# Fused block: two attentions, experts, state-space mixer, patch merge, feed-forward

A Trainium2 kernel in raw Bass, and a series of changes to it. Each change is traced through the code, then its result is given.

The kernel works through `B = 32` sequences in `NG = 8` groups of `G = 4`, and every engine runs its own `Fori(0, NG)` loop over the groups. The sync engine loads `X`, `C`, `MT`, `MB` and `LT` for a group once the seven normalisations of the previous group are counted on `xn_ready`, and later stores `X6`. The tensor engine writes eight PSUM banks, which the vector and scalar engines read out into SBUF buffers, while the GPSIMD engine does elementwise work in SBUF. Order between engines comes only from semaphores: `sem(name, n)` records how many increments a group adds, and `at(s, c)` gives `g * n + c`, so counts keep rising from group to group.

## The inputs

The reference program's inputs, by name, type and shape:

~~~text
x: float32 [32, 128, 128]
ctx_2048: float32 [32, 128, 256]
mask_BxS2_fk1: float32 [32, 128]
mask_BxS2_if0: int32 [32, 128]
L0_attn_w_qkv: float32 [8, 16, 48]
L0_attn_w_proj: float32 [8, 16, 16]
L0_attn_b_proj: float32 [128]
L0_xattn_W_src: float32 [256, 256]
L0_xattn_b_src: float32 [256]
L0_xattn_W_tgt: float32 [128, 128]
L0_xattn_b_tgt: float32 [128]
L0_xattn_W_out: float32 [128, 256]
L0_xattn_b_out: float32 [128]
L0_ffn_gate_W: float32 [128, 8]
L0_ffn_gate_b: float32 [8]
L0_ffn_W1: float32 [8, 128, 256]
L0_ffn_b1: float32 [8, 256]
L0_ffn_W2: float32 [8, 256, 128]
L0_ffn_b2: float32 [8, 128]
L0_ffn_ln_gamma: float32 [128]
L0_ffn_ln_beta: float32 [128]
L1_attn_W_in: float32 [548, 128]
L1_attn_conv_w: float32 [288, 4]
L1_attn_conv_b: float32 [288]
L1_attn_dt_bias: float32 [4]
L1_attn_A_log: float32 [4]
L1_attn_D: float32 [4]
L1_attn_norm_w: float32 [256]
L1_attn_W_out: float32 [128, 256]
L1_xattn_W_in: float32 [128, 128]
L1_xattn_b_in: float32 [128]
L1_xattn_g_res: float32 [128]
L1_xattn_g_init: float32 [256]
L1_ffn_U1: float32 [128, 32]
L1_ffn_V1: float32 [32, 512]
L1_ffn_b1: float32 [512]
L1_ffn_U2: float32 [512, 32]
L1_ffn_V2: float32 [32, 128]
L1_ffn_b2: float32 [128]
~~~

## The kernel

This version passes the check below. Parts that the changes do not touch are left out, as marked.

~~~python
from contextlib import ExitStack
import numpy as np
import concourse.bass as bass
from concourse import mybir
F32 = mybir.dt.float32
BF16 = mybir.dt.bfloat16
I32 = mybir.dt.int32
U32 = mybir.dt.uint32
ACT = mybir.ActivationFunctionType
ALU = mybir.AluOpType
AX = mybir.AxisListType
B, S, D, DC = 32, 128, 128, 256
G = 4
NG = B // G
GT = G * S
Q = 32
H0, D0 = 16, 8
H1, D1 = 8, 16
E, HID = 8, 256
EC = HID // 128
DI, NS, HM, HP = 256, 16, 4, 64
TAPS = 4
FF, RANK = 512, 32
LN_EPS = 1e-5
PATCH_EPS = 1e-3
BIG = 1e30
W_COLS = [("q0", 4 * 128), ("k0", 4 * 128), ("v0", 128), ("proj", 128),
# ... lines 28 to 30 left out
P_COLS = [("bk1", 2), ("bq1", 2), ("b1", E * EC), ("cw", 3 * TAPS), ("cb", 3), ("bff1", 4),
          ("normw", 2), ("gres", 1)]
R_COLS = [("bproj", 128), ("bv1", 128), ("bout", 128), ("gateb", E), ("gamma", 128), ("beta", 128),
          ("dtb", HM), ("alog", HM), ("dskip", HM), ("bin", 128), ("ginit", 128), ("bff2", 128)]
def places(cols):
    at, out = 0, {}
    for name, n in cols:
        out[name] = (at, at + n)
        at += n
    return out, at
W_AT, W_N = places(W_COLS)
P_AT, P_N = places(P_COLS)
R_AT, R_N = places(R_COLS)
def build(nc, x, ctx_in, mask, m_t, l_t, w_in, w_p, w_r, w_b2, w_v1, w_v2, out):
# ... lines 45 to 48 left out
    with stack:
        def sb(name, shape, dt=F32):
            return stack.enter_context(nc.sbuf_tensor(name, shape, dt))
        per = {}
        def sem(name, n=1):
            s = stack.enter_context(nc.semaphore(name))
            per[name] = n
            by_sem.append((s, n))
            return s
        by_sem = []
        def counter(g):
            def at(s, c):
                n = [k for t, k in by_sem if t is s][0]
                return g * n + c
            return at
        bank = [stack.enter_context(nc.psum_tensor(f"bank{i}", [128, 512], F32)) for i in range(8)]
        W = sb("W", [128, W_N])
        WP = sb("WP", [128, P_N])
        WR = sb("WR", [128, R_N])
# ... lines 68 to 70 left out
        ident = sb("ident", [128, 128])
        tri = sb("tri", [128, 128])
        after = sb("after", [128, 128])
        tri_bf = sb("tri_bf", [128, 128], BF16)
# ... lines 75 to 87 left out
        winn = sb("winn", [128, 128])
        def w(name, k=None, n=128):
            a, b = W_AT[name]
            return W[:, a:b] if k is None else W[:, a + k * n:a + (k + 1) * n]
        def wp(name, k=0):
            return WP[:, P_AT[name][0] + k:P_AT[name][0] + k + 1]
        def wr(name):
            return WR[:, R_AT[name][0]:R_AT[name][1]]
        def over_g(row, n=128):
            return row.unsqueeze(1).broadcast_to([128, G, n])
        X = sb("X", [128, G, D])
        C = sb("C", [128, G, DC])
        MT = sb("MT", [128, G])
        LT = sb("LT", [128, G], I32)
        MB = sb("MB", [128, G, 128])
# ... lines 103 to 108 left out
        XN = sb("XN", [128, G, D])
        XT = sb("XT", [128, GT])
        QT = sb("QT", [128, 4, GT])
        KT = sb("KT", [128, 4, GT])
# ... lines 113 to 115 left out
        SM = sb("SM", [128, 2, 4, 128])
        PT = sb("PT", [128, 2, 4, 128])
        rs = sb("rs", [128, G, H0])
        AO = sb("AO", [128, G, D])
        AT = sb("AT", [128, GT])
        CT = sb("CT", [128, 2, GT])
# ... lines 122 to 127 left out
        XL = sb("XL", [128, G, D])
# ... lines 129 to 140 left out
        HS = sb("HS", [128, 3, GT])
# ... lines 142 to 165 left out
        R = QT[:].rearrange("p b (h t) -> p b h t", h=HM)
        EX = KT[:].rearrange("p b (h t) -> p b h t", h=HM)
        Gm = sb("Gm", [128, G, 128])
        M = sb("M", [128, G, HM, 128])
        Y = CT[:].rearrange("p k (b c) -> p (k b) c", c=DI)
# ... lines 171 to 174 left out
        YT = th[:, 0:2, :, :].rearrange("p k b t -> p k (b t)")
        X4 = sb("X4", [128, G, D])
        X4b = sb("X4b", [128, G, D])
        q6 = sb("q6", [128, G])
        lf = sb("lf", [128, G])
        bi = sb("bi", [128, G])
        bw = sb("bw", [128, G])
        OH = sb("OH", [128, G, 128], BF16)
# ... lines 183 to 192 left out
        HF = M[:].rearrange("p b h t -> p b (h t)")
        Qt = QT[0:RANK, 1, :]
        X6 = sb("X6", [128, G, D])
        once = stack.enter_context(nc.semaphore("weights_loaded"))
        const_pool = stack.enter_context(nc.semaphore("pool_constants"))
        const_vec = stack.enter_context(nc.semaphore("vector_constants"))
        const_act = stack.enter_context(nc.semaphore("scalar_constants"))
        x_loaded, c_loaded, m_loaded, l_loaded = (sem(n, 16) for n in ("x_loaded", "c_loaded", "m_loaded", "l_loaded"))
        mt_loaded = sem("mt_loaded", 16)
        stored = sem("stored", 16)
        NLN = 7
        bn_done, mv_ready, ve_ready, rstd_ready = (sem(n, NLN * k) for n, k in
                                                   (("bn_done", G), ("mv_ready", G), ("ve_ready", 1), ("rstd_ready", 1)))
        xn_ready = sem("xn_ready", NLN)
        xt_psum, xt_ready = sem("xt_psum", 6), sem("xt_ready", 6)
        xb_ready = sem("xb_ready", 6)
        q_psum, k_psum, q_ready, k_ready = (sem(n, 4) for n in ("q_psum", "k_psum", "q_ready", "k_ready"))
        v_psum, v_ready = sem("v_psum"), sem("v_ready")
        NJ = H0 + H1
# ... lines 212 to 228 left out
        y_norm, x3_ready = sem("y_norm", 2), sem("x3_ready")
        z_psum, xp_psum, xp_ready, dt_psum = sem("z_psum", 2), sem("xp_psum", 3), sem("xp_ready", 3), sem("dt_psum")
        tz_ready, sz_ready = sem("tz_ready", 2), sem("sz_ready", 2)
        conv_step, th_ready, xs_ready = sem("conv_step", 12), sem("th_ready", 3), sem("xs_ready", 4)
        xh_psum, xh_ready, xd_ready = sem("xh_psum", 2), sem("xh_ready", 2), sem("xd_ready")
        dt_step, dte_ready, dtw_ready, dtl_ready, dt_ready = (
            sem("dt_step", 7), sem("dte_ready"), sem("dtw_ready"), sem("dtl_ready"), sem("dt_ready"))
        dA_ready, r_ready, seg_psum, ex_ready = sem("dA_ready"), sem("r_ready", G), sem("seg_psum", G), sem("ex_ready", G)
        g_psum, gm_ready, m_ready, y_psum = sem("g_psum"), sem("gm_ready"), sem("m_ready", G), sem("y_psum", 2)
        y_step, yss_ready, yr_ready, yt_psum, yt_ready = (
            sem("y_step", 4), sem("yss_ready", G), sem("yr_ready", 2), sem("yt_psum", 2), sem("yt_ready", 2))
        mo_psum, x4_ready = sem("mo_psum"), sem("x4_ready")
        lf_ready, lf_copied, bi_step, ohj_ready, cs_psum, nb_psum, bnd_ready, plug_psum = (
            sem(n, k) for n, k in (("lf_ready", 1), ("lf_copied", 1), ("bi_step", 3), ("ohj_ready", 1), ("cs_psum", 1),
                                   ("nb_psum", 1), ("bnd_ready", 1), ("plug_psum", 1)))
        css_ready, cr_ready, cu_ready, dp_psum, dp_ready = (
            sem(n, k) for n, k in (("css_ready", G), ("cr_ready", 2), ("cu_ready", 1), ("dp_psum", 1), ("dp_ready", 1)))
        r6_step = sem("r6_step", 4)
        x5_psum, x5_ready = sem("x5_psum"), sem("x5_ready")
        p_psum, p_ready, hf_psum, hf_ready = sem("p_psum"), sem("p_ready"), sem("hf_psum", 4), sem("hf_ready", 4)
        qf_psum, qf_ready, x6_psum, x6_ready = sem("qf_psum"), sem("qf_ready"), sem("x6_psum"), sem("x6_ready")
        sel_ready = sem("sel_ready")
        LINKS = 7
        link_sem = sem("gate_link", LINKS)
        block = stack.enter_context(nc.Block())
        @block.sync
        def _(sp):
            for dst, src in ((W, w_in), (WP, w_p), (WR, w_r), (B2, w_b2), (V1w, w_v1), (V2w, w_v2)):
                sp.dma_start(dst[:], src).then_inc(once, 16)
            with sp.Fori(0, NG) as g:
                at = counter(g)
                sp.wait_ge(xn_ready, at(xn_ready, 1 - NLN + 6))
                sp.dma_start(X[:], x_t[:, bass.ds(g * G, G), :]).then_inc(x_loaded, 16)
                sp.dma_start(C[:], c_t[:, bass.ds(g * G, G), :]).then_inc(c_loaded, 16)
                sp.dma_start(MT[:], m_t[:, bass.ds(g * G, G)]).then_inc(mt_loaded, 16)
                sp.dma_start(MB[:], mask[bass.ds(g * G, G), :].unsqueeze(0).broadcast_to([128, G, S])
                             ).then_inc(m_loaded, 16)
                sp.dma_start(LT[:], l_t[:, bass.ds(g * G, G)]).then_inc(l_loaded, 16)
                sp.wait_ge(x6_ready, at(x6_ready, 1))
                sp.dma_start(o_t[:, bass.ds(g * G, G), :], X6[:]).then_inc(stored, 16)
            sp.wait_ge(stored, 16 * NG)
        @block.gpsimd
        def _(pool):
            pg = nc.gpsimd
            nconst = [0]
            def const(ins):
                nconst[0] += 1
                ins.then_inc(const_pool, 1)
                pool.wait_ge(const_pool, nconst[0])
            const(pg.memset(ones[:], 1.0))
            const(pg.memset(ones_bf[:], 1.0))
            const(pg.memset(halfneg[:], -0.5))
            const(pg.memset(eps[:], LN_EPS))
            const(pg.affine_select(out=ident[:], in_=ones[:], pattern=[[1, 128]], compare_op=ALU.is_equal,
                                   fill=0.0, base=0, channel_multiplier=-1))
            const(pg.affine_select(out=tri[:], in_=ones[:], pattern=[[1, 128]], compare_op=ALU.is_ge,
                                   fill=0.0, base=0, channel_multiplier=-1))
            const(pg.affine_select(out=tri_bf[:], in_=ones[:], pattern=[[1, 128]], compare_op=ALU.is_ge,
                                   fill=0.0, base=0, channel_multiplier=-1))
            const(pg.affine_select(out=after[:], in_=ones[:], pattern=[[-1, 128]], compare_op=ALU.is_gt,
                                   fill=0.0, base=0, channel_multiplier=1))
            const(pg.iota(iota_row[:], pattern=[[1, 128]], base=0, channel_multiplier=0,
                          allow_small_or_imprecise_dtypes=True))
            const(pg.iota(iota_part1[:], pattern=[[0, 1]], base=1, channel_multiplier=1,
                          allow_small_or_imprecise_dtypes=True))
            const(pg.iota(base[:], pattern=[[1, 128]], base=0, channel_multiplier=-1,
                          allow_small_or_imprecise_dtypes=True))
            const(pg.tensor_scalar(base[:], base[:], 0.0, None, ALU.max))
            const(pg.memset(decay[:], float(-np.expm1(-PATCH_EPS))))
            const(pg.tensor_tensor(base[:], decay[:], base[:], ALU.pow))
# ... lines 299 to 305 left out
            const(pg.memset(xp[:], 0.0))
            with pool.Fori(0, NG) as g:
                at = counter(g)
                def plus_eps(k):
                    pool.wait_ge(mv_ready, at(mv_ready, G * (k + 1)))
                    pg.tensor_tensor(vs[:], mv[:, :, 1], eps[:, 0:G], ALU.add).then_inc(ve_ready, 1)
                    pool.wait_ge(ve_ready, at(ve_ready, k + 1))
                    ins = pg.tensor_tensor(rstd[:], vs[:], halfneg[:, 0:G], ALU.pow)
                    return ins
                pool.wait_ge(x_loaded, at(x_loaded, 16))
                pg.tensor_tensor(xb[:], X[:], over_g(wr("bproj")), ALU.add).then_inc(xb_ready, 1)
                plus_eps(0).then_inc(rstd_ready, 1)
                pool.wait_ge(mt_loaded, at(mt_loaded, 16))
                pg.tensor_tensor(bm[:], over_g(wr("bv1")), MT[:].unsqueeze(2).broadcast_to([128, G, 128]), ALU.mult
                                 ).then_inc(bm_ready, 1)
                pool.wait_ge(x1_ready, at(x1_ready, 1))
                pg.tensor_tensor(X1b[:], X1[:], over_g(wr("bout")), ALU.add).then_inc(xb_ready, 1)
                plus_eps(1).then_inc(rstd_ready, 1)
                pool.wait_ge(css_ready, at(css_ready, G))
# ... lines 325 to 327 left out
                pool.wait_ge(x2_ready, at(x2_ready, 1))
                pg.tensor_tensor(X2b[:], X2[:], over_g(wr("beta")), ALU.add).then_inc(xb_ready, 1)
                plus_eps(2).then_inc(rstd_ready, 1)
                plus_eps(3).then_inc(rstd_ready, 1)
                plus_eps(4).then_inc(rstd_ready, 1)
                pool.wait_ge(dA_ready, at(dA_ready, 1))
                for b in range(G):
                    pg.tensor_tensor(R[:, b, :, :], tri[:, :].unsqueeze(1).broadcast_to([128, HM, 128]),
                                     dA[:, b, :].unsqueeze(2).broadcast_to([128, HM, 128]),
                                     ALU.mult).then_inc(r_ready, 1)
# ... lines 338 to 347 left out
                pool.wait_ge(x4_ready, at(x4_ready, 1))
                pg.tensor_tensor(X4b[:], X4[:], over_g(wr("bin")), ALU.add).then_inc(xb_ready, 1)
                plus_eps(5).then_inc(r6_step, 1)
                pool.wait_ge(r6_step, at(r6_step, 1))
# ... lines 352 to 356 left out
                pool.wait_ge(r6_step, at(r6_step, 4))
                pg.tensor_tensor(q6[:], q6[:], halfneg[:, 0:G], ALU.pow).then_inc(xb_ready, 1)
                pool.wait_ge(xb_ready, at(xb_ready, 5))
                pg.tensor_tensor(rstd[:], rstd[:], q6[:], ALU.mult).then_inc(rstd_ready, 1)
                pool.wait_ge(x5_ready, at(x5_ready, 1))
                pg.tensor_tensor(X5b[:], X5[:], over_g(wr("bff2")), ALU.add).then_inc(xb_ready, 1)
                plus_eps(6).then_inc(rstd_ready, 1)
        @block.scalar
        def _(act):
            ac = nc.scalar
            act.wait_ge(once, 96)
            ac.activation(neg_a[:], wr("alog"), ACT.Exp).then_inc(const_act, 1)
            with act.Fori(0, NG) as g:
                at = counter(g)
                def copy_xt(k, src):
                    act.wait_ge(xt_psum, at(xt_psum, k + 1))
                    ac.copy(XT[:], src[:, :]).then_inc(xt_ready, 1)
                def exps(j0, n, scale):
                    for j in range(j0, j0 + n):
                        act.wait_ge(pt_psum, at(pt_psum, j + 1))
                        if j - j0 >= 2:
                            act.wait_ge(pv_done, at(pv_done, j - 1))
                        ac.activation(PT[:, j % 2, :, :], bank[5 + j % 2][:, :], ACT.Exp,
                                      scale=scale).then_inc(pt_ready, 1)
# ... lines 381 to 446 left out
                for k in range(4):
                    act.wait_ge(hf_psum, at(hf_psum, k + 1))
                    ac.activation(HF[:, k, :], bank[3 + k][:, :], ACT.Gelu_apprx_tanh,
                                  bias=wp("bff1", k)).then_inc(hf_ready, 1)
        @block.vector
        def _(dve):
# ... lines 453 to 462 left out
            with dve.Fori(0, NG) as g:
                at = counter(g)
                links, carried = [0], [0]
                def link(ins):
                    links[0] += 1
                    ins.then_inc(link_sem, 1)
                    dve.wait_ge(link_sem, at(link_sem, links[0]))
                def carry():
                    carried[0] += 1
                    v.memset(mark[:, carried[0]:carried[0] + 1], 0.0)
                def norm(k, src, dst):
                    for b in range(G):
                        v.bn_stats(bst[:, b, :], src[:, b, :]).then_inc(bn_done, 1)
# ... lines 476 to 481 left out
                    for b in range(G):
                        ins = v.tensor_scalar(dst[:, b, :], src[:, b, :], mv[:, b, 0:1], rstd[:, b:b + 1],
                                              ALU.subtract, ALU.mult)
                    ins.then_inc(xn_ready, 1)
                def maxima(j0, n):
                    for j in range(j0, j0 + n):
                        sc = bank[2 + (j - j0) % 3][:, :].rearrange("t (h s) -> t h s", h=4)
                        m = mx[:, (j - j0) % 16, :]
                        dve.wait_ge(s_psum, at(s_psum, j + 1))
                        v.tensor_reduce(m, sc, AX.X, ALU.max).then_inc(max_ready, 1)
                        dve.wait_ge(max_ready, at(max_ready, j + 1))
                        if j - j0 >= 2:
                            dve.wait_ge(pt_psum, at(pt_psum, j - 1))
                        v.tensor_tensor(SM[:, j % 2, :, :], sc, m.unsqueeze(2).broadcast_to([128, 4, 128]),
                                        ALU.subtract).then_inc(sm_ready, 1)
                def attended(a, heads, width, jobs):
                    for k in range(2):
                        o = bank[[7, 0][k]][:, 0:2 * heads * (width + 1)].rearrange(
                            "t (b h e) -> t b h e", b=2, h=heads)
                        dve.wait_ge(pv_done, at(pv_done, jobs))
                        v.reciprocal(rs[:, 2 * k:2 * k + 2, 0:heads], o[:, :, :, width]).then_inc(rs_ready, 1)
                        dve.wait_ge(rs_ready, at(rs_ready, 2 * a + k + 1))
                        for b in range(2):
                            ins = v.tensor_tensor(
                                AO[:, 2 * k + b, :].rearrange("t (h e) -> t h e", h=heads), o[:, b, :, 0:width],
                                rs[:, 2 * k + b, 0:heads].unsqueeze(2).broadcast_to([128, heads, width]), ALU.mult)
                        ins.then_inc(ao_ready, 1)
# ... lines 509 to 521 left out
                dve.wait_ge(att_psum, at(att_psum, 1))
                dve.wait_ge(xb_ready, at(xb_ready, 1))
                v.tensor_tensor(X1[:], bank[2][:, :].rearrange("t (b c) -> t b c", b=G), xb[:], ALU.add
                                ).then_inc(x1_ready, 1)
# ... lines 526 to 547 left out
                dve.wait_ge(att_psum, at(att_psum, 2))
                dve.wait_ge(xb_ready, at(xb_ready, 2))
                v.tensor_tensor(X2[:], bank[2][:, :].rearrange("t (b c) -> t b c", b=G), X1b[:], ALU.add
                                ).then_inc(x2_ready, 1)
# ... lines 552 to 600 left out
                norm(3, f1, boost)
                dve.wait_ge(xn_ready, at(xn_ready, 4))
                v.tensor_tensor(f1[:], boost[:], over_g(wr("gamma")), ALU.mult).then_inc(x3_ready, 1)
                dve.wait_ge(x3_ready, at(x3_ready, 1))
                dve.wait_ge(xb_ready, at(xb_ready, 3))
                v.tensor_tensor(X3[:], f1[:], X2b[:], ALU.add).then_inc(boost_ready, 1)
                dve.wait_ge(boost_ready, at(boost_ready, 2))
# ... lines 608 to 660 left out
                v.scalar_tensor_tensor(Gm[:], bank[3][:, :].rearrange("s (b t) -> s b t", b=G), 0.25,
                                       over_g(tri[:, :]), ALU.mult, ALU.mult).then_inc(gm_ready, 1)
                dve.wait_ge(gm_ready, at(gm_ready, 1))
                for b in range(G):
# ... lines 665 to 680 left out
                dve.wait_ge(l_loaded, at(l_loaded, 16))
                v.tensor_copy(lf[:], LT[:]).then_inc(lf_copied, 1)
                dve.wait_ge(cs_psum, at(cs_psum, 1))
                v.tensor_scalar(bi[:], bank[6][:, 0:G], 1.0, None, ALU.subtract).then_inc(bi_step, 1)
                dve.wait_ge(bi_step, at(bi_step, 1))
# ... lines 686 to 691 left out
                ins.then_inc(ohj_ready, 1)
                dve.wait_ge(nb_psum, at(nb_psum, 1))
                v.tensor_scalar(bnd[:], bank[6][:, 8:8 + G].unsqueeze(2).broadcast_to([128, G, 128]), 1.0, None,
                                ALU.min).then_inc(bnd_ready, 1)
                dve.wait_ge(plug_psum, at(plug_psum, 1))
                v.tensor_scalar(sel[:], bank[6][:, :].rearrange("p (b t) -> p b t", b=G), 1.0, iota_part1[:, 0:1],
                                ALU.max, ALU.is_equal).then_inc(sel_ready, 1)
                dve.wait_ge(cr_ready, at(cr_ready, 2))
                for b in range(G):
                    ins = v.scalar_tensor_tensor(cu[:, b, :], C[:, b, 0:128], cr[:, b:b + 1], gb[:], ALU.mult, ALU.mult)
                ins.then_inc(cu_ready, 1)
                dve.wait_ge(mo_psum, at(mo_psum, 1))
                dve.wait_ge(yr_ready, at(yr_ready, 2))
                for b in range(G):
                    ins = v.scalar_tensor_tensor(X4[:, b, :], bank[4][:, 128 * b:128 * b + 128], yr[:, b:b + 1],
                                                 X3[:, b, :], ALU.mult, ALU.add)
                ins.then_inc(x4_ready, 1)
                dve.wait_ge(x4_ready, at(x4_ready, 1))
                norm(5, X4, XN)
                dve.wait_ge(x5_psum, at(x5_psum, 1))
                dve.wait_ge(xb_ready, at(xb_ready, 5))
                v.tensor_tensor(X5[:], bank[0][:, :].rearrange("t (b c) -> t b c", b=G), X4b[:], ALU.add
                                ).then_inc(x5_ready, 1)
                dve.wait_ge(x5_ready, at(x5_ready, 1))
                norm(6, X5, XN)
                dve.wait_ge(p_psum, at(p_psum, 1))
                v.tensor_copy(Pt, bank[2][0:RANK, :]).then_inc(p_ready, 1)
                dve.wait_ge(qf_psum, at(qf_psum, 1))
                v.tensor_copy(Qt, bank[7][0:RANK, :]).then_inc(qf_ready, 1)
                dve.wait_ge(x6_psum, at(x6_psum, 1))
                dve.wait_ge(xb_ready, at(xb_ready, 6))
                dve.wait_ge(stored, at(stored, 0))
                v.tensor_tensor(X6[:], bank[0][:, :].rearrange("t (b c) -> t b c", b=G), X5b[:], ALU.add
                                ).then_inc(x6_ready, 1)
                assert links[0] == LINKS, links
        @block.tensor
        def _(pe):
            mm = nc.tensor.matmul
            pe.wait_ge(once, 96)
            pe.wait_ge(const_vec, 5)
            pe.wait_ge(const_pool, 18)
            with pe.Fori(0, NG) as g:
                at = counter(g)
                def turn(dst, src):
                    for b in range(G):
                        ins = nc.tensor.transpose(dst[:, 128 * b:128 * b + 128], src[:, b, :], ident[:])
                    return ins
                def attention(j0, n, heads, width, values):
                    for t in range(n + 3):
                        if t < n:
                            i, q = t // 4, Q * (t % 4)
                            dst = bank[2 + t % 3]
                            if t >= 3:
                                pe.wait_ge(sm_ready, at(sm_ready, j0 + t - 2))
                            if heads == H1:
                                mm(dst[:, :], ones_bf[q:q + 1, :], negrow[q:q + 1, :], start=True, stop=False, skip_group_check=True)
                            for b in range(G):
                                ins = mm(dst[:, 128 * b:128 * b + 128],
                                         QT[q:q + Q, i, 128 * b:128 * b + 128],
                                         KT[q:q + Q, i, 128 * b:128 * b + 128],
                                         start=heads == H0, stop=True, skip_group_check=True)
                            ins.then_inc(s_psum, 1)
                        j = t - 2
                        if 0 <= j < n:
                            pe.wait_ge(sm_ready, at(sm_ready, j0 + j + 1))
                            if j >= 2:
                                pe.wait_ge(pt_ready, at(pt_ready, j0 + j - 1))
                            for b in range(G):
                                ins = nc.tensor.transpose(bank[5 + j % 2][:, 128 * b:128 * b + 128],
                                                          SM[:, j % 2, b, :], ident[:])
                            ins.then_inc(pt_psum, 1)
                        j = t - 3
                        if j >= 0:
                            pe.wait_ge(pt_ready, at(pt_ready, j0 + j + 1))
                            for b in range(G):
                                dst = bank[[7, 0][b // 2]]
                                c = ((b % 2) * heads + j) * (width + 1)
                                ins = mm(dst[:, c:c + width + 1], PT[:, j % 2, b, :], values[:, b, j, :],
                                         start=True, stop=True)
                            ins.then_inc(pv_done, 1)
                pe.wait_ge(c_loaded, at(c_loaded, 16))
                pe.wait_ge(hf_ready, at(hf_ready, 0))
                for k in range(2):
                    for b in range(G):
                        ins = nc.tensor.transpose(bank[4 + k][:, 128 * b:128 * b + 128],
                                                  C[:, b, 128 * k:128 * k + 128], ident[:])
                    ins.then_inc(ct_psum, 1)
                pe.wait_ge(xn_ready, at(xn_ready, 1))
                turn(bank[0], XN).then_inc(xt_psum, 1)
                pe.wait_ge(xt_ready, at(xt_ready, 1))
                pe.wait_ge(ct_ready, at(ct_ready, 2))
                for i in range(4):
                    mm(bank[1 + i][:, :], w("q0", i), XT[:], start=True, stop=True).then_inc(q_psum, 1)
                    mm(bank[[5, 6, 7, 0][i]][:, :], w("k0", i), XT[:], start=True, stop=True).then_inc(k_psum, 1)
                pe.wait_ge(q_ready, at(q_ready, 1))
                for b in range(G):
                    ins = mm(bank[1][:, 128 * b:128 * b + 128], XT[:, 128 * b:128 * b + 128], w("v0"),
                             start=True, stop=True)
                ins.then_inc(v_psum, 1)
                pe.wait_ge(q_ready, at(q_ready, 4))
                pe.wait_ge(k_ready, at(k_ready, 4))
                pe.wait_ge(v_ready, at(v_ready, 1))
                attention(0, H0, H0, D0, V0)
                pe.wait_ge(ao_ready, at(ao_ready, 2))
                turn(bank[1], AO).then_inc(at_psum, 1)
                pe.wait_ge(at_ready, at(at_ready, 1))
                for b in range(G):
                    ins = mm(bank[2][:, 128 * b:128 * b + 128], AT[:, 128 * b:128 * b + 128], w("proj"),
                             start=True, stop=True)
                ins.then_inc(att_psum, 1)
                for i in range(2):
# ... lines 803 to 809 left out
                ins.then_inc(v1_psum, 1)
                pe.wait_ge(xn_ready, at(xn_ready, 2))
                turn(bank[3], XN).then_inc(xt_psum, 1)
                pe.wait_ge(xt_ready, at(xt_ready, 2))
# ... lines 814 to 828 left out
                ins.then_inc(att_psum, 1)
                pe.wait_ge(xn_ready, at(xn_ready, 3))
                turn(bank[3], XL).then_inc(xt_psum, 1)
                pe.wait_ge(xt_ready, at(xt_ready, 3))
# ... lines 833 to 841 left out
                for r in range(2):
# ... lines 843 to 859 left out
                            mm(bank[m % 3][:, :], w("w1", t), src[:], start=True, stop=False, skip_group_check=True)
                            mm(bank[m % 3][:, :], big_e[:, t // EC, :], ohM[:, r, :], start=False, stop=True,
                               skip_group_check=True).then_inc(h_psum, 1)
                        if t >= 2:
                            n = t - 2
                            m = r * E * EC + n
                            pe.wait_ge(h_vec if m % 2 else h_act, at(h_vec if m % 2 else h_act, m // 2 + 1))
                            for b in range(G):
                                ins = mm(acc[:, 128 * b:128 * b + 128], HS[:, m % 3, 128 * b:128 * b + 128],
                                         w("w2", n), start=False, stop=n == E * EC - 1, skip_group_check=True)
                            ins.then_inc(hs_used, 1)
                    pe.wait_ge(hs_used, at(hs_used, (r + 1) * E * EC))
                    nc.tensor.matmul(bank[3][0:1, 0:1], ones[:, 0:1], ones[:, 0:1], start=True, stop=True
                                     ).then_inc(eo_psum, 1)
                pe.wait_ge(xn_ready, at(xn_ready, 5))
                turn(bank[3], XN).then_inc(xt_psum, 1)
                pe.wait_ge(xt_ready, at(xt_ready, 4))
                for b in range(G):
                    ins = mm(bank[7][:, HM * b:HM * b + HM], XT[:, 128 * b:128 * b + 128], w("dt"),
                             start=True, stop=True)
                ins.then_inc(dt_psum, 1)
                for k in range(2):
                    mm(bank[k][:, :], w("xs", k), XT[:], start=True, stop=True).then_inc(xp_psum, 1)
                mm(bank[2][:, :], w("bc"), XT[:], start=True, stop=True).then_inc(xp_psum, 1)
                for k in range(2):
                    for b in range(2):
                        ins = mm(bank[4 + k][:, DI * b:DI * b + DI],
                                 XT[:, 128 * (2 * k + b):128 * (2 * k + b) + 128], w("z"), start=True, stop=True)
                    ins.then_inc(z_psum, 1)
                pe.wait_ge(xs_ready, at(xs_ready, 2))
                for b in range(G):
                    ins = mm(bank[3][:, 128 * b:128 * b + 128], Bm[:, b, :], Cm[:, b, :], start=True, stop=True)
                ins.then_inc(g_psum, 1)
                pe.wait_ge(sz_ready, at(sz_ready, 2))
                for b in range(G):
                    pe.wait_ge(r_ready, at(r_ready, b + 1))
                    if b >= 2:
                        pe.wait_ge(ex_ready, at(ex_ready, b - 1))
                    mm(bank[4 + b % 2][:, :], after[:], R[:, b, :, :].rearrange("u h t -> u (h t)"), start=True,
                       stop=True).then_inc(seg_psum, 1)
                for k in range(2):
                    pe.wait_ge(xs_ready, at(xs_ready, 3 + k))
                    turn(bank[k], xs[:, k, :, :]).then_inc(xh_psum, 1)
                pe.wait_ge(xh_ready, at(xh_ready, 2))
                for b in range(G):
                    pe.wait_ge(m_ready, at(m_ready, b + 1))
                    for h in range(HM):
                        c = 256 * (b % 2) + HP * h
                        ins = mm(bank[6 + b // 2][:, c:c + HP], M[:, b, h, :],
                                 xh[:, b, h // 2, HP * (h % 2):HP * (h % 2) + HP], start=True, stop=True)
                    if b % 2:
                        ins.then_inc(y_psum, 1)
                pe.wait_ge(y_step, at(y_step, 4))
                for k in range(2):
                    turn(bank[2 + k], Yz[:, :, 128 * k:128 * k + 128]).then_inc(yt_psum, 1)
                pe.wait_ge(yt_ready, at(yt_ready, 2))
                for b in range(G):
                    for k in range(2):
                        ins = mm(bank[4][:, 128 * b:128 * b + 128], YT[:, k, 128 * b:128 * b + 128], woutn[:, k, :],
                                 start=k == 0, stop=k == 1)
                ins.then_inc(mo_psum, 1)
                pe.wait_ge(lf_copied, at(lf_copied, 1))
                mm(bank[6][:, 0:G], tri[:], lf[:], start=True, stop=True).then_inc(cs_psum, 1)
                pe.wait_ge(ohj_ready, at(ohj_ready, 1))
                for b in range(G):
                    ins = mm(bank[6][:, 8 + b:9 + b], OH[:, b, :], ones_bf[:, 0:1], start=True, stop=True)
                ins.then_inc(nb_psum, 1)
                pe.wait_ge(bnd_ready, at(bnd_ready, 1))
                for b in range(G):
                    ins = mm(bank[6][:, 128 * b:128 * b + 128], bnd[:, b, :], tri_bf[:], start=True, stop=True)
                ins.then_inc(plug_psum, 1)
                pe.wait_ge(cu_ready, at(cu_ready, 1))
                mm(bank[7][:, :], decay[:], cu[:].rearrange("q b c -> q (b c)"), start=True, stop=True
                   ).then_inc(dp_psum, 1)
                pe.wait_ge(xn_ready, at(xn_ready, 6))
                turn(bank[5], XN).then_inc(xt_psum, 1)
                pe.wait_ge(xt_ready, at(xt_ready, 5))
# ... lines 937 to 941 left out
                ins.then_inc(x5_psum, 1)
                pe.wait_ge(xn_ready, at(xn_ready, 7))
                turn(bank[1], XN).then_inc(xt_psum, 1)
                pe.wait_ge(xt_ready, at(xt_ready, 6))
# ... lines 946 to 950 left out
                for k in range(4):
                    pe.wait_ge(hf_ready, at(hf_ready, k + 1))
                    ins = mm(bank[7][0:RANK, :], w("u2", k, RANK), HF[:, k, :], start=k == 0, stop=k == 3)
                ins.then_inc(qf_psum, 1)
# ... lines 955 to 958 left out
                ins.then_inc(x6_psum, 1)
def layout(i):
    f = np.float32
    Wt = np.zeros((128, W_N), f)
    Pc = np.zeros((128, P_N), f)
    def put(name, a, k=0):
        at = W_AT[name][0] + k
        Wt[:a.shape[0], at:at + a.shape[1]] = a
    def col(name, a, k=0):
        Pc[:a.shape[0], P_AT[name][0] + k] = a
    qkv = np.zeros((128, 384), f)
# ... lines 970 to 1028 left out
def kernel(**inputs):
    import concourse.bacc as bacc
    from concourse.bass_utils import run_bass_kernel_spmd
    i = {k: np.asarray(a) for k, a in inputs.items()}
# ... lines 1033 to 1036 left out
    for name, a in zip(names, arrays):
        a = np.ascontiguousarray(a)
        feed[f"in_{name}"] = a
        args.append(nc.dram_tensor(f"in_{name}", a.shape, mybir.dt.from_np(a.dtype), kind="ExternalInput").ap())
    args.append(nc.dram_tensor("out", (B, S, D), F32, kind="ExternalOutput").ap())
# ... lines 1042 to 1045 left out
~~~

## The check

Each version is built for the chip and then run in the instruction-level simulator with its race detector on. The run must end, and the outputs must be finite and agree with the reference within bounds. A version can fail by a data race (a PSUM bank conflict among them), a semaphore race, a deadlock, NaN or inf, wrong values, a read of memory that it has not written, or a refusal by the build. The simulator fills memory that was never written with NaN and refuses most reads of bytes that still belong to an earlier tile.

## Change 1, to the kernel above

~~~diff
--- before.py
+++ after.py
@@ -720,7 +720,7 @@
                 v.tensor_copy(Qt, bank[7][0:RANK, :]).then_inc(qf_ready, 1)
                 dve.wait_ge(x6_psum, at(x6_psum, 1))
                 dve.wait_ge(xb_ready, at(xb_ready, 6))
-                dve.wait_ge(stored, at(stored, 0))
+                dve.wait_ge(stored, at(stored, 1))
                 v.tensor_tensor(X6[:], bank[0][:, :].rearrange("t (b c) -> t b c", b=G), X5b[:], ALU.add
                                 ).then_inc(x6_ready, 1)
                 assert links[0] == LINKS, links
~~~

The change raises the vector engine's wait on `stored` before it writes `X6` from `at(stored, 0)` to `at(stored, 1)`. Two things are to be checked: whether `stored` can reach the awaited count in every group, the first included, before that group's `x6_ready` increment, and whether the previous group's store has finished reading `X6` when the vector engine overwrites it.

`stored` is declared with 16 per group, so `at(stored, 1)` is `16 * g + 1`, which is 1 in group 0. The count starts at 0. What adds to it is the sync engine's `sp.dma_start(o_t[:, bass.ds(g * G, G), :], X6[:]).then_inc(stored, 16)`, which is issued only after `sp.wait_ge(x6_ready, at(x6_ready, 1))`, a wait for 1 in group 0. `x6_ready` is raised by the vector engine's write of `X6`, directly behind the changed wait.

The circle closes in group 0: the vector engine waits for `stored` to go from 0 to 1, the store that would add 16 waits for `x6_ready` to go from 0 to 1, and the write that would add it stands behind the vector engine's wait. The sync engine never starts group 1, so the tensor engine's wait for `c_loaded` of 32 stays unmet too.

The overwrite itself is no fault. `16 * g` is already the full count of all `g` earlier stores, and the new count lies above it. The one extra increment can come only from the store of group `g` itself.

Verdict: it deadlocks.

Result: the version deadlocked.

~~~text
DeadlockException: Deadlock detected!
simulate(): machine quiescent with 15 timeline(s) still parked — deadlock:
  Core 0: SP waits for DVE, DVE waits for SP.
  The program has branches, so an instruction said to be still to come may never run.
  Core 0: SP is stuck at I-90 (DMACopy, kernel.py:268): x6_ready (Sem221) is 0 and must be >= 1. DVE I-1402 (TensorTensor, kernel.py:724) would add 1, but DVE is stuck at it.
  Core 0: DVE is stuck at I-1402 (TensorTensor, kernel.py:724): stored (Sem109) is 0 and must be >= 1. SP I-90 (DMACopy, kernel.py:268) would add 16, but SP is stuck at it.
  Core 0: ACT is stuck at I-281 (Activation, kernel.py:383): c_loaded (Sem105) is 16 and must be >= 32. SP I-77 (DMACopy, kernel.py:262) adds 16 on each pass of its loop, and SP is stuck in that loop at I-90.
  Co
~~~

## Change 2, to the kernel above

This one passes the check and is taken as given; a later change starts from it.

~~~diff
--- before.py
+++ after.py
@@ -255,18 +255,30 @@
         def _(sp):
             for dst, src in ((W, w_in), (WP, w_p), (WR, w_r), (B2, w_b2), (V1w, w_v1), (V2w, w_v2)):
                 sp.dma_start(dst[:], src).then_inc(once, 16)
-            with sp.Fori(0, NG) as g:
-                at = counter(g)
-                sp.wait_ge(xn_ready, at(xn_ready, 1 - NLN + 6))
+            sp.sem_inc(stored, 1)
+            def load_x(g):
                 sp.dma_start(X[:], x_t[:, bass.ds(g * G, G), :]).then_inc(x_loaded, 16)
+            def load_rest(g):
                 sp.dma_start(C[:], c_t[:, bass.ds(g * G, G), :]).then_inc(c_loaded, 16)
                 sp.dma_start(MT[:], m_t[:, bass.ds(g * G, G)]).then_inc(mt_loaded, 16)
                 sp.dma_start(MB[:], mask[bass.ds(g * G, G), :].unsqueeze(0).broadcast_to([128, G, S])
                              ).then_inc(m_loaded, 16)
                 sp.dma_start(LT[:], l_t[:, bass.ds(g * G, G)]).then_inc(l_loaded, 16)
+            def store(g, at):
                 sp.wait_ge(x6_ready, at(x6_ready, 1))
                 sp.dma_start(o_t[:, bass.ds(g * G, G), :], X6[:]).then_inc(stored, 16)
-            sp.wait_ge(stored, 16 * NG)
+            load_x(0)
+            load_rest(0)
+            with sp.Fori(0, NG - 1) as g:
+                at = counter(g)
+                sp.wait_ge(xn_ready, at(xn_ready, 1))
+                sp.wait_ge(xb_ready, at(xb_ready, 1))
+                load_x(g + 1)
+                sp.wait_ge(cu_ready, at(cu_ready, 1))
+                load_rest(g + 1)
+                store(g, at)
+            store(NG - 1, counter(NG - 1))
+            sp.wait_ge(stored, 16 * NG + 1)
         @block.gpsimd
         def _(pool):
             pg = nc.gpsimd
@@ -720,7 +732,7 @@
                 v.tensor_copy(Qt, bank[7][0:RANK, :]).then_inc(qf_ready, 1)
                 dve.wait_ge(x6_psum, at(x6_psum, 1))
                 dve.wait_ge(xb_ready, at(xb_ready, 6))
-                dve.wait_ge(stored, at(stored, 0))
+                dve.wait_ge(stored, at(stored, 1))
                 v.tensor_tensor(X6[:], bank[0][:, :].rearrange("t (b c) -> t b c", b=G), X5b[:], ALU.add
                                 ).then_inc(x6_ready, 1)
                 assert links[0] == LINKS, links
@@ -770,7 +782,6 @@
                                          start=True, stop=True)
                             ins.then_inc(pv_done, 1)
                 pe.wait_ge(c_loaded, at(c_loaded, 16))
-                pe.wait_ge(hf_ready, at(hf_ready, 0))
                 for k in range(2):
                     for b in range(G):
                         ins = nc.tensor.transpose(bank[4 + k][:, 128 * b:128 * b + 128],
~~~

## Change 3, to the kernel above

~~~diff
--- before.py
+++ after.py
@@ -770,7 +770,6 @@
                                          start=True, stop=True)
                             ins.then_inc(pv_done, 1)
                 pe.wait_ge(c_loaded, at(c_loaded, 16))
-                pe.wait_ge(hf_ready, at(hf_ready, 0))
                 for k in range(2):
                     for b in range(G):
                         ins = nc.tensor.transpose(bank[4 + k][:, 128 * b:128 * b + 128],
~~~

The change removes the tensor engine's wait on `hf_ready` that stood before the transposes of `C` into `bank[4]` and `bank[5]`. Two things are to be checked: whether the scalar engine's Gelu reads of those banks in the previous group are ordered before the transposes by another wait, and whether the remaining `c_loaded` wait ensures that `C` holds the current group's data.

The scalar engine's Gelu loop reads `bank[3 + k]` for `k` from 0 to 3, so `bank[4]` at `k = 1` and `bank[5]` at `k = 2`, and adds 1 to `hf_ready` each time, four per group. In the same group the tensor engine runs `pe.wait_ge(hf_ready, at(hf_ready, k + 1))` before each `u2` product, and the last of these needs `4 * g + 4`. The transposes of group `g + 1` follow on the same queue. The removed line asked there for `4 * (g + 1)`, the same number, and for 0 in group 0. The Trainium skill's page "PSUM — Partial Sum Buffer" says that updates attached to engine instructions fire on completion, so both reads have ended.

`at(c_loaded, 16)` is `16 * g + 16`, the full count of `g + 1` loads of `C`, one per trip. The next load waits for `xn_ready` of `7 * g + 7`, which `norm(6, X5, XN)` supplies after the vector engine's wait on `x5_psum`. The tensor engine raises `x5_psum` behind these transposes, so `C` keeps group `g` while they read it.

Verdict: it passes the check.

Result: the version passed the check.

## Change 4, on top of change 2

~~~diff
--- before.py
+++ after.py
@@ -782,6 +782,7 @@
                                          start=True, stop=True)
                             ins.then_inc(pv_done, 1)
                 pe.wait_ge(c_loaded, at(c_loaded, 16))
+                pe.wait_ge(hf_ready, at(hf_ready, 0))
                 for k in range(2):
                     for b in range(G):
                         ins = nc.tensor.transpose(bank[4 + k][:, 128 * b:128 * b + 128],
~~~

The change puts a tensor engine wait for `at(hf_ready, 0)` between the `c_loaded` wait and the transposes of `C` into `bank[4]` and `bank[5]`. Two things are to be checked: whether `hf_ready` can reach that count without any instruction the tensor engine issues after the wait, and whether the previous group's reads of `bank[4]` and `bank[5]` have finished when the transposes write.

`hf_ready` is declared with 4 per group, so the added wait asks for `4 * g`: 0 in group 0, and after that the four Gelu activations of every earlier group. In group `g - 1` the tensor engine itself ran `pe.wait_ge(hf_ready, at(hf_ready, k + 1))` up to `k = 3`, which is `4 * (g - 1) + 4 = 4 * g`, before the last `u2` product. That loop lies ahead of the new wait on the same queue. The count is therefore already reached when the tensor engine arrives, and nothing issued after the wait is needed.

The Gelu loop reads `bank[4]` at `k = 1` and `bank[5]` at `k = 2`, and each activation adds its increment when it has completed. A count of `4 * g` covers both reads of group `g - 1`. The vector engine's earlier read of `bank[4]` into `X4` ends before `norm(5, X4, XN)`, whose increment the tensor engine awaited with `at(xn_ready, 6)` in that group. The transposes then write banks whose readers have finished, as they did in the version it starts from.

Verdict: it passes the check.

Result: the version passed the check.
